# A change to a kernel

A Trainium2 kernel in raw Bass. Each change is traced through the code before it is run; then its result is given, and at the end why.

## The inputs

From the reference program:

~~~python
kernel_name = 'mk_adaln_ffn_d1_seqx_r4_8b305b'
~~~

The reference program's inputs, by name, type and shape:

~~~text
x: float32 [128, 64, 1024]
cond_128: float32 [128, 128]
L0_cond_W0: float32 [128, 128]
L0_cond_b0: float32 [128]
L0_cond_W1: float32 [128, 128]
L0_cond_b1: float32 [128]
L0_cond_W2: float32 [128, 8]
L0_cond_b2: float32 [8]
L0_cond_weight: float32 [8, 64, 64, 1]
L0_cond_bias_k: float32 [8, 64]
L0_ffn_base_W: float32 [1024, 1024]
L0_ffn_router_W: float32 [8, 1024]
L0_ffn_lora_A: float32 [8, 1024, 16]
L0_ffn_lora_B: float32 [8, 16, 1024]
~~~

## The kernel

This version passes the check below. Parts that the changes do not touch are left out, as marked.

~~~python
import concourse.bass as bass
from concourse import mybir
from contextlib import ExitStack
def adaln_ffn_kernel(nc, x, params, mix_t, bias_k, base_t, side, lora_b, out):
    f32, f32r = mybir.dt.float32, mybir.dt.float32r
    ALU, ACT, AX = mybir.AluOpType, mybir.ActivationFunctionType, mybir.AxisListType
    B, C, D = x.shape
    P = 128
    PAR = P // C
    NT = B // PAR
    NP = NT // 2
    K = bias_k.shape[0]
    E, R, _ = lora_b.shape
    ER = E * R
    SD = ER + E
    BANK = 512
    HALF = 4
    WP = 2
    NC = D // P
    CP = C // 2
    SCALING = 32 / 16
    TOP = 2
    B11, B21, T3, T1, T2, T4, B22 = range(7)
    BLOCK = HALF * BANK
    SIDE0 = 7 * BLOCK
    WCOLS = SIDE0 + NC * SD
    LEAD = SD
    HEAD = BANK - LEAD
    A11, A12, A22, S3, S2, S1, S4 = range(7)
# ... lines 30 to 32 left out
    bias_dram = nc.dram_tensor("bias_rows", [2, B * CP], f32)
    ctx = ExitStack()
    with ctx:
        def sem(name):
            return ctx.enter_context(nc.semaphore(name))
        top = [16512]
        def place(name, cols, dt=f32, parts=P):
            at = top[0]
            top[0] += -(-cols * 4 // 32) * 32
            return at, nc.alloc_sbuf_tensor_at(name, [parts, cols], dt, offset=at)
        def over(name, cols, at, dt=f32, parts=P):
            return nc.alloc_sbuf_tensor_at(name, [parts, cols], dt, offset=at)
        w_hi_at, w_hi = place("w_hi", WCOLS, f32r)
# ... lines 46 to 49 left out
        ya_at, ya = place("ya", 4 * BANK)
# ... lines 51 to 91 left out
        earlier = earlier2[:, :].rearrange("p (a b) -> p a b", a=E)
# ... lines 93 to 102 left out
        PCOLS = params.shape[1]
        mlp = over("mlp", PCOLS, mlp_at)
        cond_t, w0_sb, w1_sb = (mlp[:, n * P:(n + 1) * P] for n in range(3))
        w2_sb = mlp[:, 3 * P:3 * P + K]
        b0_sb, b1_sb = (mlp[:, 3 * P + K + n:3 * P + K + n + 1] for n in range(2))
        b2_sb = mlp[:, 3 * P + K + 2:3 * P + 2 * K + 2]
        h1, h2 = (over(f"h{n}", P, mlp_at + (3 + n) * P * 4 + 256) for n in range(2))
        scaled = over("scaled", C * K, u2_at)
        pick_half = over("pick_half", 2 * PAR * C, ya_at + 2 * PAR * P * 4)
        hot = over("hot", BANK, ya_at + 3 * BANK * 4, f32r)
        parity = over("parity", P, ya_at + 2 * BANK * 4)
        parity2 = over("parity2", PAR, ya_at + (2 * BANK + P) * 4)
        own_tile = over("own_tile", NT, ya_at + (2 * BANK + 2 * P) * 4)
        att_spread = over("att_spread", NT * K, p1_at)
        att_t = over("att_t", B, mid_at, parts=K)
        bk_sb = over("bk_sb", C, mid_at + 512, parts=K)
        bias_rows = over("bias_rows_sb", C, mid_at + 768)
        bias_parts = over("bias_parts", 2 * PAR * C, ya_at, parts=K)
        att, att_n, att_nm, att_sum = (over(f"att{n}", c, mid_at + 1024 + n * 32) for n, c in enumerate(
            (K, K, 1, 1)))
        pa = ctx.enter_context(nc.psum_tensor("pa", [P, 2 * BANK], f32))
        pb = ctx.enter_context(nc.psum_tensor("pb", [P, 2 * BANK], f32))
        pc = ctx.enter_context(nc.psum_tensor("pc", [P, BANK], f32))
        pd = ctx.enter_context(nc.psum_tensor("pd", [P, BANK], f32))
        y_ps = [ctx.enter_context(nc.psum_tensor(f"y_ps{h}", [P, BANK], f32)) for h in range(2)]
        mlp_ps = y_ps
        att_bc = pc[:, 0:2 * K]
        bias_ps, bias_bc = pd[:, 0:C], pd[:, C:C + 2 * PAR * C]
        BASE = slice(LEAD, LEAD + BANK)
        SMID = slice(LEAD + BANK, LEAD + BANK + ER)
        SLOG = slice(LEAD + BANK + ER, LEAD + BANK + SD)
        SALL = slice(LEAD + BANK, LEAD + BANK + SD)
        params_in, mix_i_in, bk_in, side_in, lb_in = (sem(n) for n in (
            "params_in", "mix_i_in", "bk_in", "side_in", "lb_in"))
        a_in, b_in, c_in, d_in, t1_in = (sem(n) for n in ("a_in", "b_in", "c_in", "d_in", "t1_in"))
        neg_b11_set, neg_b22_set, neg_t3_set, neg_t2_set = (sem(n) for n in (
            "neg_b11_set", "neg_b22_set", "neg_t3_set", "neg_t2_set"))
        zeros_set, consts_set, pick_set = sem("zeros_set"), sem("consts_set"), sem("pick_set")
        mlp_mm, mlp_act, att_step, att_exp = sem("mlp_mm"), sem("mlp_act"), sem("att_step"), sem("att_exp")
        att_tr, att_t_ready, bias_mm, bias_ready, bias_out = (sem(n) for n in (
            "att_tr", "att_t_ready", "bias_mm", "bias_ready", "bias_out"))
        att_bc_mm, scaled_set, summed_set, bias_bc_mm, bias_set = (sem(n) for n in (
            "att_bc_mm", "scaled_set", "summed_set", "bias_bc_mm", "bias_set"))
        mix_set = [sem(f"mix_set{m}") for m in range(2)]
        w_hi_set = [sem(f"w_hi_set{n}") for n in range(7)]
# ... lines 148 to 151 left out
        spread_set, att_rows_mm, att_rows_set = sem("spread_set"), sem("att_rows_mm"), sem("att_rows_set")
# ... lines 153 to 165 left out
        op_lo_set = [sem(f"op_lo_set{n}") for n in range(7)]
# ... lines 167 to 176 left out
        ROUTE = 12
        def first(p):
            return isinstance(p, int) and p == 0
        def last(p):
            return isinstance(p, int) and p == NP - 1
        def plain(p):
            return isinstance(p, int) and p < 2
        def opening(p):
            return isinstance(p, int) and p == 2
        def mixes_after(p):
            return not (isinstance(p, int) and p >= NP - 2)
        def over_pairs(eng, first_pair, second_pair, body):
            first_pair()
            second_pair()
            body(2, 0)
            body(3, 1)
            with eng.Fori(2, NP // 2 - 1) as i:
                for k in range(2):
                    body(i * 2 + k, k)
            for p in range(NP - 2, NP):
                body(p, p % 2)
        def w_piece(blk, n):
            at = blk * BLOCK + n * BLOCK // WP
            return slice(None), slice(at, at + BLOCK // WP)
        def half_block(n):
            return slice(None), slice(n * BLOCK // WP, (n + 1) * BLOCK // WP)
        def w_block(blk):
            return slice(None), slice(blk * BLOCK, (blk + 1) * BLOCK)
        def y_block(h, s):
            at = (2 * h + s) * BANK
            return ya[:, at:at + BANK]
        OPERAND = {A11: y_block(0, 0), A12: y_block(1, 0), S3: y_block(0, 1), A22: y_block(1, 1),
                   S2: s2[:, :], S1: s1[:, :], S4: y_block(1, 0)}
        W_SIDE = (slice(None), slice(SIDE0, WCOLS))
        block = ctx.enter_context(nc.Block())
        @block.sync
        def _(sp):
            sp.dma_start(mlp[:, :], params).then_inc(params_in, 16)
            sp.dma_start(mix_i[:, :], mix_t).then_inc(mix_i_in, 16)
            sp.dma_start(bk_sb[:, :], bias_k).then_inc(bk_in, 16)
            sp.dma_start(a_raw, base_t[0, :, :]).then_inc(a_in, 16)
            sp.dma_start(x_sb[0][:, :], x_t[0, :, :]).then_inc(x_in[0], 16)
# ... lines 219 to 225 left out
            def next_x(n):
                for m in range(2):
                    sp.wait_ge(mixed, 4 * n + m - 1)
                    sp.dma_start(x_sb[m][:, :], x_t[2 * n + m, :, :]).then_inc(x_in[m], 16)
            def next_bias(n):
                for m in range(2):
                    sp.wait_ge(y_ready, 4 * n + m - 1)
                    sp.dma_start(bias_sb[m][:, :].rearrange("p (s r) -> p s r", s=2),
                                 bias_dram.rearrange("s (t r) -> t s r", t=NT)[2 * n + m, :, :].partition_broadcast(P)
                                 ).then_inc(bias_in[m], 16)
            def load_residual(p, k):
                for s in range(2):
                    if not (isinstance(p, int) and p < 2):
                        sp.wait_ge(out_stored[k][s], 8 * (p - k))
                    sp.dma_start(out_sb[k][s][:, :], x_rows[p, s, :, :]).then_inc(res_in[k][s], 16)
# ... lines 241 to 247 left out
            def body(p, k):
                store(p - 1, 1 - k)
                if not last(p):
                    load_residual(p + 1, 1 - k)
                if mixes_after(p):
                    next_x(p + 2)
                    next_bias(p + 2)
# ... lines 255 to 268 left out
            for s, half, done in ((0, 0, out11_up), (1, 0, out21_up), (1, 1, out22_up), (0, 1, out12_done)):
                cols = slice(half * BANK, (half + 1) * BANK)
                sp.wait_ge(done, NP - 2)
                sp.dma_start(out_rows[NP - 1, s, :, cols], out_sb[1][s][:, cols]).then_inc(out_stored[1][s], 16)
            for k in range(2):
                for s in range(2):
                    sp.wait_ge(out_stored[k][s], 16 * (NP // 2) + 16 * k)
        @block.gpsimd
        def _(pool):
            nc.gpsimd.memset(ident[:, :], 0.0).then_inc(zeros_set, 1)
            nc.gpsimd.memset(earlier, 1.0).then_inc(zeros_set, 1)
            pool.wait_ge(zeros_set, 2)
            nc.gpsimd.affine_select(out=ident[:, :], in_=ident[:, :], compare_op=ALU.not_equal, fill=1.0,
                                    base=0, pattern=[[-1, P]], channel_multiplier=1).then_inc(consts_set, 1)
            nc.gpsimd.affine_select(out=earlier, in_=earlier, compare_op=ALU.is_gt, fill=0.0,
                                    base=0, pattern=[[1, E], [-1, E]], channel_multiplier=0).then_inc(consts_set, 1)
            for m in range(2):
                nc.gpsimd.memset(mix_w[m][:, :], 0.0).then_inc(zeros_set, 1)
            pool.wait_ge(a_in, 16)
            for n in range(WP):
                nc.gpsimd.tensor_copy(w_hi[w_piece(B11, n)], w_raw[w_piece(T2, n)]).then_inc(w_hi_set[B11], 1)
            for n in range(WP):
                pool.wait_ge(w_hi_set[B11], n + 1)
                nc.gpsimd.tensor_tensor(w_lo[w_piece(B11, n)], w_raw[w_piece(T2, n)],
                                        w_hi[w_piece(B11, n)].bitcast(f32), ALU.subtract).then_inc(w_lo_set[B11], 1)
            def add_to(blk, of, done):
                nc.gpsimd.dma_start(w_raw[w_block(blk)], neg[of][:, :], accum_op=ALU.add).then_inc(done, 16)
            def sum_s3(n):
                pool.wait_ge(y_ready, 4 * n + 2)
                nc.gpsimd.tensor_tensor(y_block(0, 1), y_block(0, 1), y_block(0, 0), ALU.subtract).then_inc(s3_set, 1)
            def sum_s2(n):
                pool.wait_ge(y_ready, 4 * n + 4)
                pool.wait_ge(s3_set, n - 1)
                if opening(n):
                    pool.wait_ge(a21_mm, 2)
                else:
                    pool.wait_ge(op_lo_set[S2], n - 2)
                nc.gpsimd.tensor_tensor(s2[:, :], y_block(0, 1), y_block(1, 1), ALU.add).then_inc(s2_set, 1)
            def sums_s1_s4(n):
                pool.wait_ge(s2_set, n - 1)
                if not opening(n):
                    pool.wait_ge(op_lo_set[S1], n - 2)
                    if not last(n):
                        pool.wait_ge(summed_set, 2 * n + 4)
                nc.gpsimd.tensor_tensor(s1[:, :], s2[:, :], y_block(0, 0), ALU.add).then_inc(s1_set, 1)
                pool.wait_ge(op_lo_set[A12], n + 1)
                nc.gpsimd.tensor_tensor(y_block(1, 0), y_block(1, 0), s2[:, :], ALU.subtract).then_inc(s4_set, 1)
            def add_u2(p, k):
                pool.wait_ge(u2_ready, p - 1)
                pool.wait_ge(out22_p7, p - 1)
                for s, half, done in ((1, 1, u2_in22), (0, 1, u2_in12), (1, 0, u2_in21)):
                    pool.wait_ge(res_in[k][s], 8 * (p - k) + 16)
                    o = out_sb[k][s][:, half * BANK:(half + 1) * BANK]
                    nc.gpsimd.tensor_tensor(o, o, u2[:, :], ALU.add).then_inc(done, 1)
            def first_pair():
                pool.wait_ge(t1_in, 16)
                pool.wait_ge(neg_b11_set, WP)
                add_to(T1, 0, t1_made)
                pool.wait_ge(b12_lo_set, WP)
                pool.wait_ge(neg_b22_set, WP)
                add_to(T3, 1, t3_made)
            def second_pair():
                pool.wait_ge(w_lo_set[B11], WP)
                pool.wait_ge(neg_t3_set, WP)
                add_to(T2, 0, t2_made)
                pool.wait_ge(w_lo_set[B21], WP)
                pool.wait_ge(neg_t2_set, WP)
                add_to(T4, 1, t4_made)
                sum_s3(2)
                sum_s2(2)
                sums_s1_s4(2)
            def body(p, k):
                if not last(p):
                    sum_s3(p + 1)
                add_u2(p, k)
                if not last(p):
                    sum_s2(p + 1)
                    sums_s1_s4(p + 1)
            over_pairs(pool, first_pair, second_pair, body)
        @block.tensor
        def _(pe):
            def keep_warm(times):
                for _ in range(times):
                    nc.tensor.matmul(pb[:, 0:BANK], hot[:, 0:P], hot[:, :], start=True, stop=True)
            pe.wait_ge(hot_set, 1)
            pe.wait_ge(consts_set, 1)
            keep_warm(2)
            pe.wait_ge(params_in, 16)
            nc.tensor.matmul(mlp_ps[1][:, 0:P], w0_sb, cond_t, start=True, stop=True).then_inc(mlp_mm, 1)
            keep_warm(1)
            pe.wait_ge(mlp_act, 1)
            nc.tensor.matmul(mlp_ps[0][:, 0:P], w1_sb, h1[:, :], start=True, stop=True).then_inc(mlp_mm, 1)
            keep_warm(1)
            pe.wait_ge(mlp_act, 2)
            nc.tensor.matmul(mlp_ps[1][:, 0:K], h2[:, :], w2_sb, start=True, stop=True).then_inc(mlp_mm, 1)
            keep_warm(3)
            pe.wait_ge(att_step, 4)
            pe.wait_ge(pick_set, 1)
            for m in range(2):
                nc.tensor.matmul(att_bc[:, m * K:(m + 1) * K], pick_half[:, m * P:(m + 1) * P], att_n[:, :],
                                 start=True, stop=True).then_inc(att_bc_mm, 1)
            nc.tensor.transpose(mlp_ps[0][0:K, 0:B], att_n[:, :], ident[:, :]).then_inc(att_tr, 1)
            keep_warm(2)
            pe.wait_ge(bias_parts_set, 2 * PAR)
            nc.tensor.matmul(bias_bc, nc.const_aps.tensor(1.0, (K, P)), bias_parts[:, :], start=True, stop=True
                             ).then_inc(bias_bc_mm, 1)
            def mix_chunk(n, q, j):
                m, h = q % 2, q // 2
                if h == 0 and j == 0:
                    pe.wait_ge(x_in[m], 16 * n + 16)
                    pe.wait_ge(mix_set[m], PAR * n + PAR)
                if j == 0 and not (first(n) and h == 0):
                    pe.wait_ge(y_ready, 4 * n + q - 1)
                c = h * HALF + j
                mm = nc.tensor.matmul(y_ps[q % 2][:, j * P:(j + 1) * P], x_sb[m][:, c * P:(c + 1) * P],
                                      mix_w[m][:, :], start=True, stop=True)
                if j == HALF - 1:
                    mm.then_inc(mixed, 1)
            for q in range(2):
                for j in range(HALF):
                    mix_chunk(0, q, j)
            pe.wait_ge(spread_set, 1)
            nc.tensor.matmul(pb[:, BANK:], parity[:, :], att_spread[:, :], start=True, stop=True
                             ).then_inc(att_rows_mm, 1)
            SPLITS = ((op_hi, w_hi), (op_hi, w_lo), (op_lo, w_hi))
            def wait_operand(o, p):
                count = p - 1 if o in (S3, S2, S1, S4) else p + 1
                pe.wait_ge(op_hi_set[o], count)
                pe.wait_ge(op_lo_set[o], count)
            def wait_block(p, blk, j):
                if opening(p) and j % (HALF // WP) == 0:
                    pe.wait_ge(w_lo_set[blk], j // (HALF // WP) + 1)
            def product(o, blk, to, j, begin):
                at = blk * BLOCK + j * BANK
                for n, (y, w) in enumerate(SPLITS):
                    mm = nc.tensor.matmul(to[:, 0:BANK], y[o][:, j * P:(j + 1) * P], w[:, at:at + BANK],
                                          start=(begin and j == 0 and n == 0), stop=(j == HALF - 1 and n == 2),
                                          skip_group_check=True)
                return mm
            def product_with_side(o, blk, to, j, half, begin):
                at = blk * BLOCK + j * BANK
                side = SIDE0 + (half * HALF + j) * SD
# ... lines 411 to 419 left out
            def plain_splits(hi, lo, j, begin):
                for n, (y, w) in enumerate(((hi, w_hi), (hi, w_lo), (lo, w_hi))):
                    yield (y[:, j * P:(j + 1) * P], w, (begin and j == 0 and n == 0),
                           (not begin and j == HALF - 1 and n == 2))
            def plain_head(y, w, start, stop, blk, to, j):
                at = blk * BLOCK + j * BANK
                nc.tensor.matmul(to[:, LEAD:BANK], y, w[:, at:at + HEAD], start=start, stop=stop,
                                 skip_group_check=True)
            def plain_tail(y, w, start, stop, blk, to, j, half):
                at = blk * BLOCK + j * BANK
                side = SIDE0 + (half * HALF + j) * SD
                tail = bass.AP(w[:, :].tensor, at + HEAD, [[WCOLS, P], [side - at - HEAD, 2], [1, SD]])
                return nc.tensor.matmul(to[:, BANK:BANK + 2 * SD].rearrange("p (a n) -> p a n", a=2), y, tail,
                                        start=start, stop=stop, skip_group_check=True)
            def plain_with_side(hi, lo, blk, to, j, half, begin):
                for y, w, start, stop in plain_splits(hi, lo, j, begin):
                    plain_head(y, w, start, stop, blk, to, j)
                    mm = plain_tail(y, w, start, stop, blk, to, j, half)
                return mm
            def first_product():
                hi, lo = op_hi[A11], op_lo[A11]
                passes = [list(plain_splits(hi, lo, j, True)) for j in range(HALF)]
                pe.wait_ge(a11_first_set, 1)
                pe.wait_ge(op_hi_set[A11], 1)
                pe.wait_ge(w_hi_set[B11], WP)
                pe.wait_ge(side_hi_set, 1)
                for j in range(HALF):
                    plain_head(*passes[j][0], B11, pa, j)
                    plain_tail(*passes[j][0], B11, pa, j, 0)
                for j in range(HALF):
                    if j % (HALF // WP) == 0:
                        pe.wait_ge(w_lo_set[B11], j // (HALF // WP) + 1)
                    plain_head(*passes[j][1], B11, pa, j)
                pe.wait_ge(op_lo_set[A11], 1)
                for j in range(HALF):
                    plain_head(*passes[j][2], B11, pa, j)
                    plain_tail(*passes[j][2], B11, pa, j, 0)
                pe.wait_ge(side_lo_set, 1)
                for j in range(HALF):
                    plain_tail(*passes[j][1], B11, pa, j, 0)
            def plain_product(hi, lo, high_w, low_w, to, j, begin):
                cols = slice(j * BANK, (j + 1) * BANK)
                for n, (y, w) in enumerate(((hi, high_w), (hi, low_w), (lo, high_w))):
                    mm = nc.tensor.matmul(to[:, 0:BANK], y[:, j * P:(j + 1) * P], w[:, cols],
                                          start=(begin and j == 0 and n == 0), stop=(j == HALF - 1 and n == 2),
                                          skip_group_check=True)
                return mm
            def transpose_mid(t, to=pd):
                pe.wait_ge(route_step, ROUTE * t + ROUTE)
                nc.tensor.transpose(to[:, 0:P], mid[:, :], ident[:, :]).then_inc(mid_tr, 1)
            def wait_mid(t):
                pe.wait_ge(mid_hi_ready, t + 1)
                pe.wait_ge(mid_lo_ready, t + 1)
            def up(half, to, begin, done):
                cols = slice(half * BANK, (half + 1) * BANK)
                for n, (m, w) in enumerate(((mid_hi, lb_hi), (mid_hi, lb_lo), (mid_lo, lb_hi))):
                    mm = nc.tensor.matmul(to[:, :], m[:, :], w[:, cols], start=(begin and n == 0), stop=(n == 2),
                                          skip_group_check=True)
                mm.then_inc(done, 1)
            def plain_up_base(half, to):
                for m, w in ((mid_hi, lb_hi), (mid_hi, lb_lo), (mid_lo, lb_hi)):
                    at = half * BANK
                    nc.tensor.matmul(to[:, LEAD:BANK], m[:, :], w[:, at:at + HEAD], start=False, stop=True,
                                     skip_group_check=True)
                    mm = nc.tensor.matmul(to[:, BANK:BANK + LEAD], m[:, :], w[:, at + HEAD:at + BANK], start=False,
                                          stop=True, skip_group_check=True)
                mm.then_inc(plain_up, 1)
            def plain_pair(p):
# ... lines 488 to 491 left out
                def wait_low(done, j):
                    if first(p) and j % (HALF // WP) == 0:
                        pe.wait_ge(done, j // (HALF // WP) + 1)
                if first(p):
                    first_product()
                    pe.wait_ge(bk_in, 16)
                    pe.wait_ge(bias_set, 2)
                    nc.tensor.matmul(bias_ps, att_t[:, :], bk_sb[:, :], start=True, stop=True).then_inc(bias_mm, 1)
                    for q in range(2, 4):
                        for j in range(HALF):
                            mix_chunk(0, q, j)
                else:
                    wait_operand(A11, p)
                    pe.wait_ge(plain_out, 1)
                    for j in range(HALF):
# ... lines 507 to 594 left out
            def body(p, k):
                def mixed_in(q, j):
                    if not last(p):
                        mix_chunk(p + 1, q, j)
                wait_operand(A11, p)
                if opening(p):
                    pe.wait_ge(plain_out, 5)
# ... lines 602 to 674 left out
                mm.then_inc(p3_mm, 1)
                up(1, pc, False, up12_mm)
            over_pairs(pe, lambda: plain_pair(0), lambda: plain_pair(1), body)
        @block.scalar
        def _(act):
            nc.scalar.activation(warm[:, :], nc.const_aps.tensor(0.0, (P, 1)), ACT.Gelu)
            def take_hi(blk, n):
                nc.scalar.activation(w_hi[w_piece(blk, n)], w_raw[w_piece(T4 if blk == B21 else blk, n)],
                                     ACT.Copy).then_inc(w_hi_set[blk], 1)
            def negate(blk, to, done):
                for n in range(WP):
                    nc.scalar.activation(neg[to][half_block(n)], w_raw[w_piece(blk, n)], ACT.Copy,
                                         scale=-1.0).then_inc(done, 1)
            def place_mix(n, m):
                act.wait_ge(summed_set, 2 * n + m + 1)
                if first(n):
                    act.wait_ge(zeros_set, 4)
                else:
                    act.wait_ge(mixed, 4 * n + m - 1)
                for b in range(PAR):
                    rows = slice(b * C, (b + 1) * C)
                    dst = mix_w[m][rows, :].rearrange("i (s b c) -> i s b c", s=2, b=PAR)
                    nc.scalar.copy(dst[:, :, b, :], summed[m][rows, :].rearrange("i (s c) -> i s c", s=2)
                                   ).then_inc(mix_set[m], 1)
            act.wait_ge(params_in, 16)
            act.wait_ge(mlp_mm, 1)
            nc.scalar.activation(h1[:, :], mlp_ps[1][:, 0:P], ACT.Gelu, bias=b0_sb).then_inc(mlp_act, 1)
            act.wait_ge(mlp_mm, 2)
            nc.scalar.activation(h2[:, :], mlp_ps[0][:, 0:P], ACT.Gelu, bias=b1_sb).then_inc(mlp_act, 1)
            nc.scalar.activation(warm[:, :], nc.const_aps.tensor(0.0, (P, 1)), ACT.Exp)
            act.wait_ge(att_step, 2)
            nc.scalar.activation(exps[:, :], att[:, :], ACT.Exp, bias=att_nm[:, :],
                                 accum_out=att_sum[:, :]).then_inc(att_exp, 1)
            act.wait_ge(att_tr, 1)
            nc.scalar.copy(att_t[:, :], mlp_ps[0][0:K, 0:B]).then_inc(att_t_ready, 1)
            act.wait_ge(bk_in, 16)
            act.wait_ge(att_t_ready, 1)
            for b in range(2 * PAR):
                nc.scalar.activation(bias_parts[:, b * C:(b + 1) * C], bk_sb[:, :], ACT.Copy,
                                     scale=att_t[:, b:b + 1]).then_inc(bias_parts_set, 1)
            place_mix(0, 0)
            act.wait_ge(bias_bc_mm, 1)
            for m in range(2):
                nc.scalar.copy(bias_sb[m][:, :].rearrange("p (s b c) -> p b s c", s=2, b=PAR),
                               bias_bc[:, m * P:(m + 1) * P].rearrange("p (b s c) -> p b s c", s=2, b=PAR)
                               ).then_inc(bias_set, 1)
            place_mix(0, 1)
            act.wait_ge(side_in, 16)
            nc.scalar.activation(w_hi[W_SIDE], w_raw[W_SIDE], ACT.Copy).then_inc(side_hi_set, 1)
            def first_a11_high(m, done):
                act.wait_ge(y_ready, m + 1)
                cols = (slice(None), slice(None), m, slice(None))
                nc.scalar.activation(op_hi[A11][:, :].rearrange("p (j m r) -> p j m r", j=HALF, m=2)[cols],
                                     y_block(0, 0).rearrange("p (j m r) -> p j m r", j=HALF, m=2)[cols],
                                     ACT.Copy).then_inc(done, 1)
            def keep_biases():
                act.wait_ge(bias_mm, 1)
                nc.scalar.copy(bias_rows[:, :], bias_ps).then_inc(bias_ready, 1)
                act.wait_ge(bias_ready, 1)
                act.dma_start(bias_dram.rearrange("s (b c) -> b s c", b=B),
                              bias_rows[:, :].rearrange("b (s c) -> b s c", s=2)).then_inc(bias_out, 16)
            def split_high(o, p, set_by, count):
                act.wait_ge(set_by, count)
                if o in (S3, S2, S1, S4):
                    if not opening(p):
                        act.wait_ge(op_mm[o], p - 2)
                elif not first(p):
                    act.wait_ge(op_mm[o], p)
                nc.scalar.activation(op_hi[o][:, :], OPERAND[o], ACT.Copy).then_inc(op_hi_set[o], 1)
            def exponents(t):
                act.wait_ge(route_step, ROUTE * t + 2)
                nc.scalar.activation(exps[:, :], logits[:, :], ACT.Exp, bias=neg_max[:, :]).then_inc(exps_ready, 1)
            def split_mid(t, up_done, count, of=pd):
                act.wait_ge(mid_tr, t + 1)
                if up_done is not None:
                    act.wait_ge(up_done, count)
                nc.scalar.activation(mid_hi[:, :], of[:, 0:P], ACT.Copy).then_inc(mid_hi_ready, 1)
            def keep_p1(p):
                act.wait_ge(p1_mm, p + 1)
                if not opening(p):
                    act.wait_ge(u2_ready, p - 2)
                    act.wait_ge(side_b_kept, p - 2)
                nc.scalar.activation(p1[:, :], pa[:, LEAD:LEAD + BANK + SD], ACT.Copy).then_inc(p1_kept, 1)
            def split_a21(p):
                act.wait_ge(y_ready, 4 * p + 2)
                if not first(p):
                    act.wait_ge(a21_mm, p)
                nc.scalar.activation(a21_hi[:, :], y_block(0, 1), ACT.Copy).then_inc(a21_hi_set, 1)
            def first_pair():
                first_a11_high(0, a11_first_set)
                first_a11_high(1, op_hi_set[A11])
                split_a21(0)
                act.wait_ge(att_rows_mm, 1)
                nc.scalar.copy(att_rows[:, :], pb[:, BANK:]).then_inc(att_rows_set, 1)
                act.wait_ge(b_in, 16)
                for n in range(WP):
                    take_hi(B21, n)
                keep_biases()
                split_high(A12, 0, y_ready, 4)
                split_high(A22, 0, y_ready, 4)
                act.wait_ge(a_in, 16)
                negate(T2, 0, neg_b11_set)
                act.wait_ge(c_in, 16)
                for n in range(WP):
                    nc.scalar.activation(w_hi[w_piece(T4, n)], w_raw[w_piece(T3, n)], ACT.Copy
                                         ).then_inc(b12_hi_set, 1)
                act.wait_ge(d_in, 16)
                for n in range(WP):
                    take_hi(B22, n)
                for m in range(2):
                    place_mix(1, m)
                negate(B22, 1, neg_b22_set)
                exponents(0)
                act.wait_ge(lb_in, 16)
                nc.scalar.activation(lb_hi[:, :], lb_raw[:, :], ACT.Copy).then_inc(lb_hi_set, 1)
                exponents(1)
                act.wait_ge(bias_out, 16)
                split_mid(0, None, 0)
                split_high(A11, 1, y_ready, 6)
                split_mid(1, plain_up, 2, pc)
                split_a21(1)
                split_high(A12, 1, y_ready, 8)
                for m in range(2):
                    place_mix(2, m)
                split_high(A22, 1, y_ready, 8)
# ... lines 800 to 851 left out
        def _(dve):
            def take_lo(blk, n):
                dve.wait_ge(w_hi_set[blk], n + 1)
                nc.vector.tensor_tensor(w_lo[w_piece(blk, n)], w_raw[w_piece(T4 if blk == B21 else blk, n)],
                                        w_hi[w_piece(blk, n)].bitcast(f32), ALU.subtract).then_inc(w_lo_set[blk], 1)
            def scale_mix(n, m, to):
                dve.wait_ge(summed_set, 2 * n + m)
                nc.vector.tensor_tensor(to[:, :].rearrange("p (c k) -> p c k", k=K),
                                        mix_i[:, :].rearrange("p (c k) -> p c k", k=K),
                                        att_rows[:, bass.ts(2 * n + m, K)].unsqueeze(1).broadcast_to([P, C, K]),
                                        ALU.mult).then_inc(scaled_set, 1)
            def sum_mix(n, m, of):
                dve.wait_ge(scaled_set, 2 * n + m + 1)
                if not first(n):
                    dve.wait_ge(mix_set[m], PAR * n)
                nc.vector.tensor_reduce(summed[m][:, :], of[:, :].rearrange("p (c k) -> p c k", k=K), AX.X,
                                        ALU.add).then_inc(summed_set, 1)
            dve.wait_ge(consts_set, 1)
            nc.vector.tensor_copy(hot[:, :].rearrange("j (b p) -> j b p", b=2 * PAR),
                                  ident[:, 0:2 * PAR].unsqueeze(2).broadcast_to([P, 2 * PAR, P])).then_inc(hot_set, 1)
            nc.vector.tensor_copy(pick_half[:, :].rearrange("j (b p) -> j b p", b=2 * PAR),
                                  ident[:, 0:2 * PAR].unsqueeze(2).broadcast_to([P, 2 * PAR, C])).then_inc(pick_set, 1)
            by_tile = ident[:, :].rearrange("j (t b) -> j t b", b=PAR)
            nc.vector.tensor_reduce(parity2[:, :], by_tile.rearrange("j t b -> j b t"), AX.X, ALU.add
                                    ).then_inc(pick_set, 1)
            nc.vector.tensor_reduce(own_tile[:, :], by_tile, AX.X, ALU.add).then_inc(pick_set, 1)
            dve.wait_ge(pick_set, 2)
            nc.vector.tensor_copy(parity[:, :].rearrange("j (b i) -> j b i", b=PAR),
                                  parity2[:, :].unsqueeze(2).broadcast_to([P, PAR, C])).then_inc(pick_set, 1)
            dve.wait_ge(mlp_mm, 3)
            dve.wait_ge(params_in, 16)
            nc.vector.tensor_tensor(att[:, :], mlp_ps[1][:, 0:K], b2_sb, ALU.add).then_inc(att_step, 1)
            dve.wait_ge(att_step, 1)
            nc.vector.tensor_reduce(att_nm[:, :], att[:, :], AX.X, ALU.max, negate=True).then_inc(att_step, 1)
            dve.wait_ge(att_exp, 1)
            nc.vector.reciprocal(att_sum[:, :], att_sum[:, :]).then_inc(att_step, 1)
            dve.wait_ge(att_step, 3)
            nc.vector.tensor_scalar(att_n[:, :], exps[:, :], att_sum[:, :], None, ALU.mult).then_inc(att_step, 1)
            dve.wait_ge(mix_i_in, 16)
            dve.wait_ge(att_bc_mm, 2)
            for m in range(2):
                if m:
                    dve.wait_ge(summed_set, m)
                nc.vector.tensor_tensor(scaled[:, :].rearrange("p (c k) -> p c k", k=K),
                                        mix_i[:, :].rearrange("p (c k) -> p c k", k=K),
                                        att_bc[:, m * K:(m + 1) * K].unsqueeze(1).broadcast_to([P, C, K]),
                                        ALU.mult).then_inc(scaled_set, 1)
                sum_mix(0, m, scaled)
            dve.wait_ge(pick_set, 4)
            nc.vector.tensor_tensor(att_spread[:, :].rearrange("j (t k) -> j t k", k=K),
                                    own_tile[:, :].unsqueeze(2).broadcast_to([P, NT, K]),
                                    att_n[:, :].unsqueeze(1).broadcast_to([P, NT, K]), ALU.mult).then_inc(spread_set, 1)
            def low_side():
                dve.wait_ge(side_hi_set, 1)
                nc.vector.tensor_tensor(w_lo[W_SIDE], w_raw[W_SIDE], w_hi[W_SIDE].bitcast(f32),
                                        ALU.subtract).then_inc(side_lo_set, 1)
            dve.wait_ge(bias_set, 2)
            def add_bias(n, q):
                m, h = q % 2, q // 2
                dve.wait_ge(mixed, 4 * n + q + 1)
                if h == 0 and not first(n):
                    dve.wait_ge(bias_in[m], 16 * n)
                    dve.wait_ge(op_lo_set[A11], n)
                    if isinstance(n, int) and n < 3:
                        dve.wait_ge(a21_lo_set, n)
                    else:
                        dve.wait_ge(s1_set, n - 2)
                        dve.wait_ge(op_lo_set[S3], n - 2)
                if h == 1 and not first(n):
                    dve.wait_ge(op_lo_set[A22], n)
                    if isinstance(n, int) and n < 3:
                        dve.wait_ge(op_lo_set[A12], n)
                    else:
                        dve.wait_ge(op_lo_set[S4], n - 2)
                to = ya[:, 2 * h * BANK:2 * (h + 1) * BANK].rearrange("p (s j m r) -> p j s m r", s=2, j=HALF, m=2)
                nc.vector.tensor_tensor(to[:, :, :, m, :],
                                        y_ps[q % 2][:, :].rearrange("p (j s r) -> p j s r", j=HALF, s=2),
                                        bias_sb[m][:, :].rearrange("p (s r) -> p s r", s=2).unsqueeze(1).broadcast_to(
                                            [P, HALF, 2, C]),
                                        ALU.add).then_inc(y_ready, 1)
            def split_low(o, p):
                if o == A11 and first(p):
                    dve.wait_ge(a11_first_set, 1)
                dve.wait_ge(op_hi_set[o], p - 1 if o in (S3, S2, S1, S4) else p + 1)
                nc.vector.tensor_tensor(op_lo[o][:, :], OPERAND[o], op_hi[o][:, :].bitcast(f32),
                                        ALU.subtract).then_inc(op_lo_set[o], 1)
            def route_logits(t, log):
                nc.vector.tensor_copy(logits[:, :], log).then_inc(route_step, 1)
                dve.wait_ge(route_step, ROUTE * t + 1)
                nc.vector.tensor_reduce(neg_max[:, :], logits[:, :], AX.X, ALU.max, negate=True).then_inc(route_step, 1)
            def route_choice(t):
                other = logits[:, :].unsqueeze(1).broadcast_to([P, E, E])
                own = logits[:, :].unsqueeze(2).broadcast_to([P, E, E])
                nc.vector.tensor_tensor(beats[:, :, 0:E], other, own, ALU.is_gt).then_inc(route_step, 1)
                nc.vector.tensor_tensor(ties, other, own, ALU.is_equal).then_inc(route_step, 1)
                dve.wait_ge(route_step, ROUTE * t + 4)
                nc.vector.tensor_tensor(beats[:, :, E:2 * E], ties, earlier, ALU.mult).then_inc(route_step, 1)
                dve.wait_ge(route_step, ROUTE * t + 5)
                nc.vector.tensor_reduce(rank[:, :], beats, AX.X, ALU.add).then_inc(route_step, 1)
                dve.wait_ge(route_step, ROUTE * t + 6)
                nc.vector.tensor_scalar(chosen[:, :], rank[:, :], float(TOP), None, ALU.is_lt).then_inc(route_step, 1)
            def route_weigh(t, raw):
                dve.wait_ge(route_step, ROUTE * t + 7)
                dve.wait_ge(exps_ready, t + 1)
                nc.vector.tensor_tensor(picked[:, :], exps[:, :], chosen[:, :], ALU.mult).then_inc(route_step, 1)
                dve.wait_ge(route_step, ROUTE * t + 8)
                nc.vector.tensor_reduce(total[:, :], picked[:, :], AX.X, ALU.add).then_inc(route_step, 1)
# ... lines 959 to 961 left out
                nc.vector.tensor_scalar(gate[:, :], picked[:, :], inv_total[:, :], SCALING,
                                        ALU.mult, ALU.mult).then_inc(route_step, 1)
                dve.wait_ge(route_step, ROUTE * t + 11)
                if not first(t):
                    dve.wait_ge(mid_tr, t)
                nc.vector.tensor_tensor(mid[:, :].rearrange("p (e r) -> p e r", e=E),
                                        raw.rearrange("p (e r) -> p e r", e=E),
                                        gate[:, :].unsqueeze(2).broadcast_to([P, E, R]),
                                        ALU.mult).then_inc(route_step, 1)
            def split_mid(t, of=pd):
                dve.wait_ge(mid_hi_ready, t + 1)
                nc.vector.tensor_tensor(mid_lo[:, :], of[:, 0:P], mid_hi[:, :].bitcast(f32),
                                        ALU.subtract).then_inc(mid_lo_ready, 1)
            def add_into(k, s, half, src, done):
                o = out_sb[k][s][:, half * BANK:(half + 1) * BANK]
                nc.vector.tensor_tensor(o, src, o, ALU.add).then_inc(done, 1)
            def finish_out12(p, k):
                dve.wait_ge(up12_mm, p - 1)
                dve.wait_ge(u2_in12, p - 1)
                add_into(k, 0, 1, pc[:, :], out12_done)
            def finish_odd(p, k):
                dve.wait_ge(up21_mm, p - 1)
                dve.wait_ge(out21_p74, p - 1)
                add_into(k, 1, 0, pd[:, :], out21_up)
                dve.wait_ge(up22_mm, p - 1)
                dve.wait_ge(out22_p5, p - 1)
                add_into(k, 1, 1, pc[:, :], out22_up)
            def add_side_b(p):
                dve.wait_ge(p4_mm, p + 1)
                nc.vector.tensor_tensor(side_b[:, :], pb[:, SALL], p1[:, BANK:], ALU.add).then_inc(side_b_kept, 1)
                dve.wait_ge(side_b_kept, p - 1)
                route_logits(2 * p + 1, side_b[:, ER:])
                route_choice(2 * p + 1)
                route_weigh(2 * p + 1, side_b[:, 0:ER])
            def add_p7(p, k):
                dve.wait_ge(p7_mm, p - 1)
                dve.wait_ge(res_in[k][1], 8 * (p - k) + 16)
                add_into(k, 1, 1, pb[:, BASE], out22_p7)
            def make_u2(p):
                dve.wait_ge(p6_mm, p - 1)
                dve.wait_ge(p1_kept, p - 1)
                if opening(p):
                    dve.wait_ge(summed_set, 2 * p + 4)
                else:
                    dve.wait_ge(u2_in21, p - 2)
                nc.vector.tensor_tensor(u2[:, :], pd[:, :], p1[:, 0:BANK], ALU.add).then_inc(u2_ready, 1)
            def add_p12(p, k):
                dve.wait_ge(res_in[k][0], 8 * (p - k) + 16)
                add_into(k, 0, 0, pa[:, BASE], out11_p12)
            def add_p5(p, k):
                dve.wait_ge(p5_mm, p - 1)
                dve.wait_ge(u2_in22, p - 1)
                add_into(k, 1, 1, pc[:, :], out22_p5)
            def add_up11_p74(p, k):
                dve.wait_ge(up11_mm, p - 1)
                dve.wait_ge(out11_p12, p - 1)
                add_into(k, 0, 0, pd[:, :], out11_up)
                dve.wait_ge(u2_in21, p - 1)
                add_into(k, 1, 0, pb[:, BASE], out21_p74)
            def split_a21(p):
                dve.wait_ge(a21_hi_set, p + 1)
                nc.vector.tensor_tensor(a21_lo[:, :], y_block(0, 1), a21_hi[:, :].bitcast(f32),
                                        ALU.subtract).then_inc(a21_lo_set, 1)
            def mix_for(n):
                for m in range(2):
                    scale_mix(n, m, scaled)
                    sum_mix(n, m, scaled)
            def plain_add(p, s):
                dve.wait_ge(res_in[p][s], 16)
                dve.wait_ge(plain_up, 4 * p + 2 * s + 2)
                add_into(p, s, 0, (pb if s else pa)[:, BASE], plain_out)
                add_into(p, s, 1, (pd if s else pc)[:, :], plain_out)
            def first_pair():
                add_bias(0, 0)
                add_bias(0, 1)
                split_low(A11, 0)
                low_side()
                split_a21(0)
                for n in range(WP):
                    take_lo(B21, n)
                add_bias(0, 2)
                add_bias(0, 3)
                split_low(A12, 0)
                split_low(A22, 0)
                dve.wait_ge(att_rows_set, 1)
                mix_for(1)
                for n in range(WP):
                    dve.wait_ge(b12_hi_set, n + 1)
                    nc.vector.tensor_tensor(w_hi[w_piece(T2, n)], w_raw[w_piece(T3, n)],
                                            w_hi[w_piece(T4, n)].bitcast(f32), ALU.subtract).then_inc(b12_lo_set, 1)
                dve.wait_ge(c11_mm, 1)
                route_logits(0, pa[:, SLOG])
                route_choice(0)
                route_weigh(0, pa[:, SMID])
                dve.wait_ge(neg_b22_set, WP)
                for n in range(WP):
                    take_lo(B22, n)
                add_bias(1, 0)
                dve.wait_ge(lb_hi_set, 1)
                nc.vector.tensor_tensor(lb_lo[:, :], lb_raw[:, :], lb_hi[:, :].bitcast(f32),
                                        ALU.subtract).then_inc(lb_lo_set, 1)
                dve.wait_ge(c21_mm, 1)
                route_logits(1, pb[:, SLOG])
                route_choice(1)
                route_weigh(1, pb[:, SMID])
                split_mid(0)
                add_bias(1, 1)
                split_low(A11, 1)
                add_bias(1, 2)
                plain_add(0, 0)
                add_bias(1, 3)
                split_mid(1, pc)
                split_a21(1)
                split_low(A12, 1)
                mix_for(2)
                plain_add(0, 1)
                split_low(A22, 1)
# ... lines 1079 to 1123 left out
            def body(p, k):
# ... lines 1125 to 1141 left out
                if mixes:
                    dve.wait_ge(op_lo_set[S1], p - 1)
                    scale_mix(p + 2, 0, s1)
                    sum_mix(p + 2, 0, s1)
# ... lines 1146 to 1175 left out
def lay_out(np, x, cond_128, L0_cond_W0, L0_cond_b0, L0_cond_W1, L0_cond_b1, L0_cond_W2, L0_cond_b2, L0_cond_weight,
            L0_cond_bias_k, L0_ffn_base_W, L0_ffn_router_W, L0_ffn_lora_A, L0_ffn_lora_B):
    P = 128
    K, C = L0_cond_bias_k.shape
    D = L0_ffn_base_W.shape[0]
# ... lines 1181 to 1185 left out
    return dict(x=x, params=params, mix_t=np.tile(mix.transpose(3, 2, 1, 0).reshape(C, -1), (P // C, 1)),
                bias_k=L0_cond_bias_k.reshape(K, C // 2, 2).transpose(0, 2, 1).reshape(K, C), base_t=base_t,
                side=columns.reshape(D // P, P, -1).transpose(1, 0, 2).reshape(P, -1), lora_b=L0_ffn_lora_B)
def kernel(**inputs):
# ... lines 1190 to 1194 left out
    for name, laid in lay_out(np, **{n: np.asarray(a) for n, a in inputs.items()}).items():
        a = np.ascontiguousarray(laid)
        arrays[f"in_{name}"] = a
        args.append(nc.dram_tensor(f"in_{name}", a.shape, mybir.dt.from_np(a.dtype), kind="ExternalInput").ap())
    shape = inputs['x'].shape
    args.append(nc.dram_tensor("out", shape, mybir.dt.float32, kind="ExternalOutput").ap())
# ... lines 1201 to 1204 left out
~~~

## The check

Each version is built for the chip and then run in the instruction-level simulator with its race detector on. The run must end, and the outputs must be finite and agree with the reference within bounds. A version can fail by a data race, a semaphore race, a deadlock, NaN or inf, wrong values, a read of memory that it has not written, or a refusal by the build. The simulator fills memory that was never written with NaN and refuses most reads of bytes that still belong to an earlier tile.

## Change 1, to the kernel above

~~~diff
--- before.py
+++ after.py
@@ -117,7 +117,7 @@
         att_t = over("att_t", B, mid_at, parts=K)
         bk_sb = over("bk_sb", C, mid_at + 512, parts=K)
         bias_rows = over("bias_rows_sb", C, mid_at + 768)
-        bias_parts = over("bias_parts", 2 * PAR * C, ya_at, parts=K)
+        bias_parts = over("bias_parts", 2 * PAR * C, ya_at)
         att, att_n, att_nm, att_sum = (over(f"att{n}", c, mid_at + 1024 + n * 32) for n, c in enumerate(
             (K, K, 1, 1)))
         pa = ctx.enter_context(nc.psum_tensor("pa", [P, 2 * BANK], f32))
@@ -126,7 +126,7 @@
         pd = ctx.enter_context(nc.psum_tensor("pd", [P, BANK], f32))
         y_ps = [ctx.enter_context(nc.psum_tensor(f"y_ps{h}", [P, BANK], f32)) for h in range(2)]
         mlp_ps = y_ps
-        att_bc = pc[:, 0:2 * K]
+        att_bc = [to[:, 0:K] for to in (pc, pa)]
         bias_ps, bias_bc = pd[:, 0:C], pd[:, C:C + 2 * PAR * C]
         BASE = slice(LEAD, LEAD + BANK)
         SMID = slice(LEAD + BANK, LEAD + BANK + ER)
@@ -282,8 +282,14 @@
                                     base=0, pattern=[[-1, P]], channel_multiplier=1).then_inc(consts_set, 1)
             nc.gpsimd.affine_select(out=earlier, in_=earlier, compare_op=ALU.is_gt, fill=0.0,
                                     base=0, pattern=[[1, E], [-1, E]], channel_multiplier=0).then_inc(consts_set, 1)
+            nc.gpsimd.memset(bias_parts[:, :], 0.0).then_inc(zeros_set, 1)
             for m in range(2):
                 nc.gpsimd.memset(mix_w[m][:, :], 0.0).then_inc(zeros_set, 1)
+            pool.wait_ge(pick_set, 3)
+            pool.wait_ge(att_step, 4)
+            nc.gpsimd.tensor_tensor(att_spread[:, :].rearrange("j (t k) -> j t k", k=K),
+                                    own_tile[:, :].unsqueeze(2).broadcast_to([P, NT, K]),
+                                    att_n[:, :].unsqueeze(1).broadcast_to([P, NT, K]), ALU.mult).then_inc(spread_set, 1)
             pool.wait_ge(a_in, 16)
             for n in range(WP):
                 nc.gpsimd.tensor_copy(w_hi[w_piece(B11, n)], w_raw[w_piece(T2, n)]).then_inc(w_hi_set[B11], 1)
@@ -352,25 +358,35 @@
                     nc.tensor.matmul(pb[:, 0:BANK], hot[:, 0:P], hot[:, :], start=True, stop=True)
             pe.wait_ge(hot_set, 1)
             pe.wait_ge(consts_set, 1)
+            copies = P // K
+            def copied(cols):
+                return cols.unsqueeze(1).broadcast_to([P, copies, K])
+            def copies_of(to):
+                return to.rearrange("p (a k) -> p a k", k=K)
             keep_warm(2)
             pe.wait_ge(params_in, 16)
             nc.tensor.matmul(mlp_ps[1][:, 0:P], w0_sb, cond_t, start=True, stop=True).then_inc(mlp_mm, 1)
-            keep_warm(1)
+            keep_warm(2)
             pe.wait_ge(mlp_act, 1)
             nc.tensor.matmul(mlp_ps[0][:, 0:P], w1_sb, h1[:, :], start=True, stop=True).then_inc(mlp_mm, 1)
-            keep_warm(1)
+            keep_warm(2)
             pe.wait_ge(mlp_act, 2)
-            nc.tensor.matmul(mlp_ps[1][:, 0:K], h2[:, :], w2_sb, start=True, stop=True).then_inc(mlp_mm, 1)
-            keep_warm(3)
+            nc.tensor.matmul(copies_of(mlp_ps[1][:, 0:P]), h2[:, :], copied(w2_sb), start=True, stop=True
+                             ).then_inc(mlp_mm, 1)
+            keep_warm(4)
             pe.wait_ge(att_step, 4)
             pe.wait_ge(pick_set, 1)
             for m in range(2):
-                nc.tensor.matmul(att_bc[:, m * K:(m + 1) * K], pick_half[:, m * P:(m + 1) * P], att_n[:, :],
-                                 start=True, stop=True).then_inc(att_bc_mm, 1)
+                nc.tensor.matmul(copies_of((pa if m else pc)[:, 0:P]), pick_half[:, m * P:(m + 1) * P],
+                                 copied(att_n[:, :]), start=True, stop=True).then_inc(att_bc_mm, 1)
             nc.tensor.transpose(mlp_ps[0][0:K, 0:B], att_n[:, :], ident[:, :]).then_inc(att_tr, 1)
-            keep_warm(2)
+            keep_warm(1)
+            pe.wait_ge(pick_set, 4)
+            pe.wait_ge(spread_set, 1)
+            nc.tensor.matmul(pb[:, BANK:], parity[:, :], att_spread[:, :], start=True, stop=True
+                             ).then_inc(att_rows_mm, 1)
             pe.wait_ge(bias_parts_set, 2 * PAR)
-            nc.tensor.matmul(bias_bc, nc.const_aps.tensor(1.0, (K, P)), bias_parts[:, :], start=True, stop=True
+            nc.tensor.matmul(bias_bc, nc.const_aps.tensor(1.0, (P, P)), bias_parts[:, :], start=True, stop=True
                              ).then_inc(bias_bc_mm, 1)
             def mix_chunk(n, q, j):
                 m, h = q % 2, q // 2
@@ -387,9 +403,7 @@
             for q in range(2):
                 for j in range(HALF):
                     mix_chunk(0, q, j)
-            pe.wait_ge(spread_set, 1)
-            nc.tensor.matmul(pb[:, BANK:], parity[:, :], att_spread[:, :], start=True, stop=True
-                             ).then_inc(att_rows_mm, 1)
+            keep_warm(2)
             SPLITS = ((op_hi, w_hi), (op_hi, w_lo), (op_lo, w_hi))
             def wait_operand(o, p):
                 count = p - 1 if o in (S3, S2, S1, S4) else p + 1
@@ -446,14 +460,14 @@
                 for j in range(HALF):
                     plain_head(*passes[j][0], B11, pa, j)
                     plain_tail(*passes[j][0], B11, pa, j, 0)
+                pe.wait_ge(op_lo_set[A11], 1)
+                for j in range(HALF):
+                    plain_head(*passes[j][2], B11, pa, j)
+                    plain_tail(*passes[j][2], B11, pa, j, 0)
                 for j in range(HALF):
                     if j % (HALF // WP) == 0:
                         pe.wait_ge(w_lo_set[B11], j // (HALF // WP) + 1)
                     plain_head(*passes[j][1], B11, pa, j)
-                pe.wait_ge(op_lo_set[A11], 1)
-                for j in range(HALF):
-                    plain_head(*passes[j][2], B11, pa, j)
-                    plain_tail(*passes[j][2], B11, pa, j, 0)
                 pe.wait_ge(side_lo_set, 1)
                 for j in range(HALF):
                     plain_tail(*passes[j][1], B11, pa, j, 0)
@@ -688,7 +702,7 @@
             def place_mix(n, m):
                 act.wait_ge(summed_set, 2 * n + m + 1)
                 if first(n):
-                    act.wait_ge(zeros_set, 4)
+                    act.wait_ge(zeros_set, 5)
                 else:
                     act.wait_ge(mixed, 4 * n + m - 1)
                 for b in range(PAR):
@@ -709,8 +723,9 @@
             nc.scalar.copy(att_t[:, :], mlp_ps[0][0:K, 0:B]).then_inc(att_t_ready, 1)
             act.wait_ge(bk_in, 16)
             act.wait_ge(att_t_ready, 1)
+            act.wait_ge(zeros_set, 3)
             for b in range(2 * PAR):
-                nc.scalar.activation(bias_parts[:, b * C:(b + 1) * C], bk_sb[:, :], ACT.Copy,
+                nc.scalar.activation(bias_parts[0:K, b * C:(b + 1) * C], bk_sb[:, :], ACT.Copy,
                                      scale=att_t[:, b:b + 1]).then_inc(bias_parts_set, 1)
             place_mix(0, 0)
             act.wait_ge(bias_bc_mm, 1)
@@ -888,24 +903,19 @@
             dve.wait_ge(att_step, 3)
             nc.vector.tensor_scalar(att_n[:, :], exps[:, :], att_sum[:, :], None, ALU.mult).then_inc(att_step, 1)
             dve.wait_ge(mix_i_in, 16)
-            dve.wait_ge(att_bc_mm, 2)
             for m in range(2):
+                dve.wait_ge(att_bc_mm, m + 1)
                 if m:
                     dve.wait_ge(summed_set, m)
                 nc.vector.tensor_tensor(scaled[:, :].rearrange("p (c k) -> p c k", k=K),
                                         mix_i[:, :].rearrange("p (c k) -> p c k", k=K),
-                                        att_bc[:, m * K:(m + 1) * K].unsqueeze(1).broadcast_to([P, C, K]),
+                                        att_bc[m].unsqueeze(1).broadcast_to([P, C, K]),
                                         ALU.mult).then_inc(scaled_set, 1)
                 sum_mix(0, m, scaled)
-            dve.wait_ge(pick_set, 4)
-            nc.vector.tensor_tensor(att_spread[:, :].rearrange("j (t k) -> j t k", k=K),
-                                    own_tile[:, :].unsqueeze(2).broadcast_to([P, NT, K]),
-                                    att_n[:, :].unsqueeze(1).broadcast_to([P, NT, K]), ALU.mult).then_inc(spread_set, 1)
             def low_side():
                 dve.wait_ge(side_hi_set, 1)
                 nc.vector.tensor_tensor(w_lo[W_SIDE], w_raw[W_SIDE], w_hi[W_SIDE].bitcast(f32),
                                         ALU.subtract).then_inc(side_lo_set, 1)
-            dve.wait_ge(bias_set, 2)
             def add_bias(n, q):
                 m, h = q % 2, q // 2
                 dve.wait_ge(mixed, 4 * n + q + 1)
@@ -1032,7 +1042,9 @@
                 add_into(p, s, 0, (pb if s else pa)[:, BASE], plain_out)
                 add_into(p, s, 1, (pd if s else pc)[:, :], plain_out)
             def first_pair():
+                dve.wait_ge(bias_set, 1)
                 add_bias(0, 0)
+                dve.wait_ge(bias_set, 2)
                 add_bias(0, 1)
                 split_low(A11, 0)
                 low_side()
~~~

### Trace

1. The hunks, in order.
   - `bias_parts` at `ya_at` grows from K to 128 partitions.
   - `att_bc` becomes two slices, one in `pc` and one in `pa`.
   - GpSimd gains a memset of `bias_parts` (`zeros_set`) and takes over the `att_spread` product (waits on `pick_set` 3 and `att_step` 4).
   - TensorE gets helpers with a broadcast moving operand, and other `keep_warm` counts (bank `pb[:, 0:BANK]`). Its `att_rows` matmul moves earlier, and the `bias_bc` matmul contracts over P.
   - Two passes in `first_product` swap.
   - ScalarE waits on `zeros_set` 5 and 3, and writes `bias_parts[0:K]`.
   - VectorE waits on `att_bc_mm` m+1, loses the spread product with its `pick_set` 4 wait, and splits its `bias_set` 2 wait into 1 and 2.

2. Sizes. `P = 128` and `PAR * C = P`. `parity` pairs with `att_spread` into one bank, and `att_n` is transposed to `[K, B]` from 128 rows, so B is 128. By the two-half layout, C = 64, PAR = 2, NT = 64 and NT*K = 512, which gives K = 8. Then `copies` is 16.

3. Does the wider `bias_parts` run into a neighbour? It takes 256 fp32, bytes 0 to 1024 of `ya`. `pick_half` starts at 2*2*128*4 = 2048 and ends at 3072, `parity` is at 4096, `parity2` at 4608, `own_tile` at 5120, and `hot` runs from 6144 to 8192. Nothing overlaps. Lines 51 to 91 are left out; the printed overlays at `ya_at` are these alone.

4. Who writes partitions 8 to 127 before the matmul reads them? `nc.gpsimd.memset(bias_parts[:, :], 0.0).then_inc(zeros_set, 1)` does. The count runs `ident` 1, `earlier` 2, `bias_parts` 3, `mix_w` 4 and 5. All five come from one engine, whose queue is strict FIFO, so value 3 names the `bias_parts` memset. ScalarE executes `act.wait_ge(zeros_set, 3)` before writing rows 0:K, and TensorE waits `bias_parts_set` for 2*PAR = 4. The memset therefore precedes the write, which precedes the read. `place_mix` for n = 0 waits 5, the new total, so both `mix_w` memsets are covered.

5. The product over 128 rows is ones times `bias_parts`, with zeros below row K, so the sum is unchanged. The ones operand `(P, P)` and the moving `[128, 256]` agree in partitions, and the output is 256 columns of `pd` in one bank.

6. GpSimd's spread reads `own_tile`. On VectorE the `pick_set` order is `pick_half` 1, `parity2` 2, `own_tile` 3, `parity` 4, all in one FIFO queue. `pool.wait_ge(pick_set, 3)` thus covers `own_tile`, and `att_step` 4 is the `att_n` write. All operands lie in SBUF, as the Trainium skill requires since GpSimd has no PSUM port. The shapes are `[P, 64, 8]` on all three.

7. VectorE formerly read `own_tile` itself and later overwrites it; is GpSimd's read now ordered? `add_bias(0, 2)` writes within bytes 4096 to 8192 of `ya`. It waits `mixed` 3, from `mix_chunk(0, 2, 3)`, which TensorE issues after `pe.wait_ge(spread_set, 1)`. Matmuls complete in program order (the Trainium skill, TensorE page), so `mixed` 3 also follows the `parity` read and the added `keep_warm` reads of `hot`. The `att_n` read by GpSimd is ordered against later VectorE work on `mid_lo` through `spread_set`, `att_rows_mm`, `att_rows_set` and `dve.wait_ge(att_rows_set, 1)`. This is closed for all three buffers.

8. The moved `att_rows` matmul needs `parity`, which was previously covered because VectorE waited `pick_set` 4 before spreading. The new line `pe.wait_ge(pick_set, 4)` replaces that. `att_spread` is covered by `spread_set`. The output `pb[:, BANK:]` is the second bank of `pb`; `keep_warm` writes the first. ScalarE's copy of `pb[:, BANK:]` may run beside the new `keep_warm(2)`, but the banks differ, so there is no collision.

9. The broadcast matmuls: `copied(w2_sb)` is `[P, 16, 8]` with a zero step in the middle, and the output view `[P, 16, 8]` covers 128 contiguous columns. Contraction is over 128 partitions on both sides. Column block 0 holds the old result, and VectorE reads `mlp_ps[1][:, 0:K]`. The wider write reuses columns that ScalarE read for `h1`; `mlp_act` 2 follows that read. A repeated source is only a moving read; the destination names each element once.

10. `att_bc`: m = 0 goes to `pc`, m = 1 to `pa`, the same on both engines: `(pc, pa)` against `(pa if m else pc)`. With `att_bc_mm` 1 VectorE may read `pc` while TensorE still writes `pa`. These are separate banks, since `pa` is two whole banks and `pc` one. The old single-bank layout would have collided here, which explains the split.

11. Does `first_product` overwrite `pa` while VectorE still reads `att_bc[1]`? TensorE waits `a11_first_set`, set after `y_ready` 1. `y_ready` 1 comes from `add_bias(0, 0)`, and that waits `mixed` 1, behind `mix_set`, behind `summed_set` 1; on VectorE itself it stands after `sum_mix(0, 1)`, which waits `scaled_set` 2, the reading product. The read is finished by then. The new start flags clear the bank's bits.

12. The swapped passes: start is true only for j = 0 of pass 0, in head and tail, and that group still runs first. Passes 1 and 2 are pure accumulation, so the order changes only rounding. `op_lo_set[A11]` now comes before `w_lo_set[B11]`. VectorE reaches `split_low(A11, 0)` with needs from ScalarE alone, and GpSimd's `w_lo` does not wait on TensorE's products, so no cycle arises.

13. Could GpSimd's wait on `att_step` 4 hang? The chain is params, three matmuls, two Gelu and an Exp, and VectorE steps. From GpSimd it needs only `consts_set`, incremented earlier. TensorE before `spread_set` needs `hot_set`, `pick_set` and `att_step`. ScalarE needs `zeros_set` 3 and 5, both issued before GpSimd blocks, and `bias_bc_mm`, which follows `spread_set`. There is no cycle.

14. The split `bias_set` wait: ScalarE copies m = 0 (value 1), then m = 1 (value 2). `add_bias(0, 0)` reads `bias_sb[0]` after 1, and `add_bias(0, 1)` reads `bias_sb[1]` after 2. Does `add_bias(0, 0)` overwrite `bias_parts` too soon? `bias_set` 1 follows `bias_bc_mm`, hence the matmul read, hence the memset too. It also covers `pick_half`, as `att_bc_mm` 2 was already met. VectorE does not touch `pd` there. TensorE's later write of `bias_ps` into `pd` still waits `bias_set` 2, after both ScalarE reads.

15. Left-out lines in `plain_pair` and around lines 51 to 91 and 219 to 225 hold further overlays and waits; the diff leaves them alone and nothing printed conflicts.

16. No fault was found. The riskiest new access is GpSimd reading `own_tile` in `ya`, closed by `pe.wait_ge(spread_set, 1)` ahead of the `mixed` count that `add_bias(0, 2)` waits for. The forecast is that the version passes.

Verdict before the run: it passes the check (chance of passing: 86 in 100).

### Result

The version passed the check.

## Why change 1 passed

A near version failed with a data race:

~~~text
PsumBankConflict: PSUM bank conflict (core 0): DVE READ(pc) and the earlier PE WRITE(pc) both use PSUM bank 4, partitions 0-31, and nothing orders them: the earlier instruction is PE instruction #15 and engine DVE is only synchronized with PE instructions through #14.
Prior Instruction I-596 :  PE Matmult out=[dt.float32@pc_set+128:[[512, 128], [1, 128]]] in=[dt.float32@att1_125_set:[[8, 128], [0, 16], [1, 8]], dt.float32@pick_half_114_set+128:[[256, 128], [1, 128]]] start_tensor_calc=True stop_tensor_calc=True tile_size=(128, 128) tile_position=(0, 0)  update:S[att_bc_mm]++1
[cut]
~~~

From that version to this one:

~~~diff
--- before.py
+++ after.py
@@ -127,5 +127,5 @@
         y_ps = [ctx.enter_context(nc.psum_tensor(f"y_ps{h}", [P, BANK], f32)) for h in range(2)]
         mlp_ps = y_ps
-        att_bc = [pc[:, m * P:m * P + K] for m in range(2)]
+        att_bc = [to[:, 0:K] for to in (pc, pa)]
         bias_ps, bias_bc = pd[:, 0:C], pd[:, C:C + 2 * PAR * C]
         BASE = slice(LEAD, LEAD + BANK)
@@ -378,5 +378,5 @@
             pe.wait_ge(pick_set, 1)
             for m in range(2):
-                nc.tensor.matmul(copies_of(pc[:, m * P:(m + 1) * P]), pick_half[:, m * P:(m + 1) * P],
+                nc.tensor.matmul(copies_of((pa if m else pc)[:, 0:P]), pick_half[:, m * P:(m + 1) * P],
                                  copied(att_n[:, :]), start=True, stop=True).then_inc(att_bc_mm, 1)
             nc.tensor.transpose(mlp_ps[0][0:K, 0:B], att_n[:, :], ident[:, :]).then_inc(att_tr, 1)
~~~

The easiest place to break is the read of the attention broadcast. The change replaces VectorE's single `dve.wait_ge(att_bc_mm, 2)` by `dve.wait_ge(att_bc_mm, m + 1)` inside the loop. With m = 0, VectorE may read the first result once the count is 1, while TensorE is still running the matmul for m = 1.

That is safe only because the two results lie in different banks: `att_bc = [to[:, 0:K] for to in (pc, pa)]` on the reading side, and `copies_of((pa if m else pc)[:, 0:P])` on the writing side. `pc` is one bank, and `pa` is a separate tensor of two.

The near version kept both results in `pc`, at `m * P`. Its message names a TensorE write to `pc_set+128`, the m = 1 matmul, and a DVE read of `pc` in PSUM bank 4, with DVE synchronized one PE instruction short, through #14 of #15. The columns are disjoint, but the bank and partitions are shared, and the PSUM page of the Trainium skill makes bank × quadrant the unit of collision. In the kernel before the change both results also shared `pc`; there the wait for 2 before either read protected them.

GpSimd's moved read of `own_tile` also holds: `mixed` 3 follows TensorE's `pe.wait_ge(spread_set, 1)`, and VectorE overwrites those bytes only after it.

On a chip. No chip run of this version is shown, and a pass in the simulator leaves that open.

The trace in hindsight. The forecast was right. Step 10 decided it: it placed the two results in separate banks and said that a single bank would collide under the weaker wait, which is what the near version's run reports. Its phrase "The old single-bank layout would have collided here" holds for the new wait; the old wait for 2 kept the old kernel safe.

Step 4's counts recount correctly: `bias_parts` brings `zeros_set` to 3 and the two `mix_w` memsets to 5. Step 7's order through `mixed` 3 also holds. Step 12 errs in one clause: VectorE does not reach `split_low(A11, 0)` with needs from ScalarE alone, since `add_bias(0, 0)` and `add_bias(0, 1)` before it wait for TensorE's `mixed` 1 and 2. TensorE issues those matmuls before `first_product`, so the step's conclusion that no cycle arises stands.

Step 2 inferred C = 64 and K = 8; the message's `[8, 128], [0, 16], [1, 8]` confirms K = 8 and 16 copies. Steps 3 and 15 rested partly on left-out overlays, and the pass settles those doubts for the simulator only.

To carry over. When a wait for several matmuls is split so that a reader starts after the first, check that the later matmuls write a different PSUM bank, or at least other quadrants, since disjoint columns of one bank still collide.
